# A change to a kernel

A Trainium2 kernel in raw Bass. Each change is traced through the code before it is run; then its result is given, and at the end why.

## The inputs

The reference program's inputs, by name, type and shape:

~~~text
x: float32 [1250, 1024]
src: int32 [41250]
dst: int32 [41250]
edge_weight: float32 [41250]
L0_gnn_bias: float32 [1024]
L0_mix_W_qkv: float32 [1024, 3072]
L0_mix_qn_w: float32 [1024]
L0_mix_kn_w: float32 [1024]
L0_mix_W_out: float32 [1024, 1024]
L0_mix_b_out: float32 [1024]
L0_ffn_norm_scale: float32 [1024]
L0_ffn_gate_w: float32 [1024, 8]
L0_ffn_gate_b: float32 [8]
L0_ffn_mlp1_w: float32 [8, 1024, 512]
L0_ffn_mlp1_b: float32 [8, 512]
L0_ffn_mlp2_w: float32 [8, 256, 1024]
L0_ffn_mlp2_b: float32 [8, 1024]
~~~

## The kernel

This version passes the check below. Parts that the changes do not touch are left out, as marked.

~~~python
from contextlib import ExitStack
import concourse.bass as bass
from concourse import mybir
F32 = mybir.dt.float32
F16 = mybir.dt.float16
I32 = mybir.dt.int32
U32 = mybir.dt.uint32
ALU = mybir.AluOpType
ACT = mybir.ActivationFunctionType
AX = mybir.AxisListType
ENG = mybir.EngineType
P = 128
N, D = 1250, 1024
TT = 125
NT = N // TT
KT = D // P
HEADS = 16
PAIRS = HEADS // 2
AT_UNITS = PAIRS * NT // 2
E, HID = 8, 256
BIAS = 2 * HID + D
# ... lines 22 to 29 left out
STEPS = (GROUPS + 2) * G
Q_GROUPS = GROUPS - KV_GROUPS
assert 6 < Q_GROUPS < 12
GRP = [(0, 418), (418, 416), (834, 416)]
GW = 418
AW = 2 * TT
PIECE = 2048
N_PIECE_Q, N_PIECE_O, N_PIECE_E = 4, 4, 3
PIECES = 32
EARLY = 2 * NT + 2
QUARTER = PIECE // 4
QUARTERS = 4 * (PIECES - EARLY)
assert QUARTERS == 4 * NT
BLOCKS = (2 * N + E * (P - 1)) // P
# ... lines 44 to 49 stand in the diff
B_AT = A_AT + 65536
C_AT = B_AT + 32768
S_AT = C_AT + 32768
TOP = 212800
def build_gps_layer(nc, x, src, dst, edge_weight, gnn_bias, w_qkv, qn_w, kn_w, w_flat, b_out,
                    norm_scale, gate_w, gate_b, mlp1_b, mlp2_b, out):
    scratch = lambda name, shape, dt: nc.dram_tensor(name, shape, dt, kind="Internal").ap()
    split_dram = scratch("split_dram", [2, PIECES, P, PIECE], F16)
    wg_dram = scratch("wg_dram", [2, D * D], F16)
    t_dram = scratch("t_dram", [N, D], F32)
    with ExitStack() as ctx:
        arena = ctx.enter_context(nc.sbuf_tensor("arena", [P, TOP // 4], F32))
        bank = [ctx.enter_context(nc.psum_tensor(f"bank{b}", [P, 512], F32)) for b in range(6)]
        windows = ctx.enter_context(nc.psum_tensor("windows", [P, G * P], F32))
        bank += [windows[:, 0:512], windows[:, 512:1024]]
        sem = lambda name: ctx.enter_context(nc.semaphore(name))
        def view(at, shape, dt=F32):
            size = 2 if dt == F16 else 4
            n = 1
            for s in shape:
                n *= s
            assert at % 4 == 0 and at + n * size <= TOP, (at, shape)
            v = arena[:, at // 4:at // 4 + -(-n * size // 4)]
            if dt != F32:
                v = v.bitcast(dt)
            v = v[:, 0:n]
            if len(shape) == 2:
                v = v.rearrange("p (a b) -> p a b", a=shape[0])
            if len(shape) == 3:
                v = v.rearrange("p (a b c) -> p a b c", a=shape[0], b=shape[1])
            return v
        class Place:
            def __init__(self, at, end):
                self.at, self.end = at, end
            def __call__(self, shape, dt=F32):
                n = 2 if dt == F16 else 4
                for s in shape:
                    n *= s
                v = view(self.at, shape, dt)
                self.at += -(-n // 32) * 32
                assert self.at <= self.end, (self.at, self.end)
                return v
        S = Place(S_AT, TOP)
        ident = S([P])
        ones = S([P])
        upper = S([P])
        zeros = S([P], F16)
# ... lines 97 to 115 stand in the diff
        acc_lo_part = [tail([8 * P], F16) for _ in range(6)]
        tail.at = after_q
        eps_row = tail([N])
        att = [tail([AW]) for _ in range(2)]
        quarter = [tail([QUARTER])]
        quarter_part = [tail([2, QUARTER], F16)]
        w_acc = view(C_AT, [WINDOWS * P])
        C = Place(C_AT, S_AT)
# ... lines 124 to 128 left out
        w_first = C([3]); w_last = C([3]); ends_i = C([3, 2], I32); n_win = C([3]); first = C([3])
# ... lines 130 to 135 left out
        B = Place(B_AT, C_AT)
        part = [B([2, PIECE], F16) for _ in range(2)]
        wide = stage + [p.rearrange("p a b -> p (a b)").bitcast(F32) for p in part]
        b_work = B.at
        xs = [B([D]) for _ in range(4)]
        B.at = b_work
        knw = B([D])
        kw = B([512])
        kt_ = [B([D], F16) for _ in range(2)]
# ... lines 145 to 169 stand in the diff
        arena16 = arena[:, :].bitcast(F16)
        C = Place(C_AT, S_AT)
        bias = C([3 * BIAS])
        T = C
        hb = T([2 * HID]); glu = T([HID]); lin = T([HID]); sg = T([HID]); act = T([HID])
        actT = T([2, 2, P], F16)
        blk_i = T([BLOCKS], I32); bias_i = T([BLOCKS], I32); exp_i = T([BLOCKS], I32); base_i = T([E + 1], I32)
        T2 = Place(table_at, TOP)
        rows = [T2([D]) for _ in range(2)]
        row_idx = [T2([1], I32) for _ in range(2)]
        rowT = [T2([2, KT, P], F16) for _ in range(2)]
        ysb = [T2([D]) for _ in range(2)]
        to_idx = [T2([1], I32) for _ in range(2)]
        R = Place(24576, A_AT)
        oh = [R([NT, E]) for _ in range(2)]
        both = R([NT, E]); rank = R([NT, E]); tot = R([NT, E]); pre = R([NT, E])
        cnt = R([E]); cnt_i = R([E], I32); nblk = R([E]); cum = R([E + 1])
# ... lines 187 to 192 left out
        place_hot = R([2 * NT, P], F16); block_token = R([2 * NT, BLOCKS], F16); block_hot = R([2 * NT, BLOCKS])
        R2 = Place(A_AT, A_AT + 40000)
        block_p = R2([2, 2 * NT, BLOCKS], F16); p_hl = R2([2, 2 * NT], F16)
        prob = R([2, NT]); pe_ = R([NT]); pden = R([NT]); idx_f = R([NT, E])
# ... lines 197 to 201 left out
        part_hi = sem("part_hi"); part_lo = [sem(f"part_lo{h}") for h in range(2)]; wkv_scaled = sem("wkv_scaled"); piece_done = sem("piece_done")
        part_out = [sem(f"part_out{h}") for h in range(2)]
        table_mm = sem("table_mm"); table_step = sem("table_step"); table_done = sem("table_done")
        knw_in = sem("knw_in"); qn_in = sem("qn_in"); qn_ready = sem("qn_ready"); acc_zero = sem("acc_zero")
        gate_w_ready = sem("gate_w_ready"); t_whole = sem("t_whole");
        kv_mm = sem("kv_mm"); k_sq = sem("k_sq"); kw_ready = sem("kw_ready"); k_hi = sem("k_hi")
        k_ss = sem("k_ss"); k_sd = sem("k_sd"); k_rs = sem("k_rs"); v_hi = sem("v_hi")
# ... lines 209 to 215 stand in the diff
        at_mm = sem("at_mm"); at_f = sem("at_f"); at_hi = sem("at_hi"); at_done = sem("at_done")
        acc_hi = sem("acc_hi"); acc_lo = sem("acc_lo")
        acc_out = sem("acc_out")
        wg_in = [sem(f"wg_in{h}") for h in range(2)]; wo_in = [sem(f"wo_in{h}") for h in range(2)]; mixc_in = sem("mixc_in"); mixc_ready = sem("mixc_ready")
        xm_in = [sem(f"xm_in{h}") for h in range(2)]
        xb_ready = sem("xb_ready"); mix_mm = sem("mix_mm"); x1_half = sem("x1_half")
# ... lines 222 to 242 left out
        START = 1
        class Steps:
            def __init__(self, eng, s):
                self.eng, self.s, self.base, self.n = eng, s, 0, 0
            def done(self, ins):
                self.n += 1
                ins.then_inc(self.s, 1)
                self.eng.wait_ge(self.s, self.base + self.n)
# ... lines 251 to 259 left out
        def tok(i, n=TT):
            return bass.ds(i * TT, n)
        x_rows = x.rearrange("(i p) d -> i p d", p=TT)
        t_rows = t_dram.rearrange("(i p) d -> i p d", p=TT)
        base_rows = out[0:N].rearrange("(i p) d -> i p d", p=TT)
        wkv_rows = w_qkv.rearrange("(k p) c -> k p c", p=P)
        def tile_dma(eng, to, frm, s):
            for a, b in ((0, 112), (112, TT)):
# ... lines 268 to 273 stand in the diff
            for i in range(2):
                tile_dma(sp, xs[i], x_rows[i], x_in[i])
            sp.wait_ge(edges_in, 1)
            for t_i, a in ((src_i, src), (dst_i, dst), (ew, edge_weight)):
                full = (CHUNKS - 1) * P
# ... lines 279 to 286 left out
            def load_wkv(m):
                if m >= 4:
                    sp.wait_ge(part_lo[m % 2], (m - 2) // 2)
                sp.dma_start(wide[m % 4], wkv_rows[m, :, D:3 * D]).then_inc(stage_in[m % 4], 16)
# ... lines 291 to 298 left out
            sp.dma_start(qnw, qn_w).then_inc(qn_in, 16)
# ... lines 300 to 323 left out
            def load_wq(t, h):
                if t > 0:
                    sp.wait_ge(q_mm, 6 * t + 3 * h - 3)
                for hl in range(2):
                    sp.dma_start(wq[h][:, hl].rearrange("p k c -> p (k c)"), split_dram[hl, t, :, h * D:(h + 1) * D]).then_inc(wq_in[h], 16)
            def load_wo(hl):
                for m in range(N_PIECE_O):
                    sp.dma_start(wo[:, hl, 2 * m:2 * m + 2, :], split_dram[hl, N_PIECE_Q + m].rearrange("p (k c) -> p k c", c=D)).then_inc(wo_in[hl], 16)
            def load_wg():
                for half in range(2):
                    for hl in range(2):
                        sp.dma_start(wg[:, hl, :, half * 512:half * 512 + 512],
                                     wg_dram[hl].rearrange("(k p c) -> p k c", p=P, c=D)[:, :, half * 512:half * 512 + 512]).then_inc(wg_in[half], 16)
            for h in range(2):
                sp.wait_ge(part_out[h], 32 * N_PIECE_Q // 2)
            load_wq(0, 0)
            store(EARLY - 2, 0)
            sp.wait_ge(kv_mm, 4 * NT)
            load_wq(0, 1)
            store(EARLY - 1, 1)
            for h in range(2):
                sp.wait_ge(part_out[h], 32 * EARLY // 2)
            load_wo(0)
            load_wq(1, 0)
            load_wq(1, 1)
            load_wq(2, 0)
            wg_win = wg_dram.rearrange("l (w m c) -> l m w c", m=P, c=P)
            for k in range(KT):
                sp.wait_ge(acc_lo, k + 1)
                for hl, part_ in enumerate((acc_hi_part[:, k, :], acc_lo_part[k])):
                    sp.dma_start(wg_win[hl, :, 8 * k:8 * k + 8, :], part_.rearrange("p (w c) -> p w c", c=P)).then_inc(acc_out, 16)
                if k == 3:
# ... lines 356 to 363 stand in the diff
            sp.dma_start(gate_f, gate_w).then_inc(mixc_in, 16)
            sp.wait_ge(q_mm, 21)
            sp.dma_start(gate_bias, gate_b.partition_broadcast(P)).then_inc(mixc_in, 16)
            def load_expert(e, s):
                w1, w2 = eslot[e % 3]
                m = N_PIECE_Q + N_PIECE_O + N_PIECE_E * e
                for hl in range(2):
                    for to, n in ((w1[:, hl, 0:PIECE], 0), (w1[:, hl, PIECE:2 * PIECE], 1), (w2[:, hl, :], 2)):
                        sp.dma_start(to, split_dram[hl, m + n]).then_inc(s, 16)
# ... lines 373 to 379 stand in the diff
                    sp.wait_ge(quarter_lo, 8 * t + j - 1)
                    apart(sp)
                m, c = divmod(j, 4)
                sp.dma_start(quarter[j % 2], w_flat[bass.ds(EARLY + 2 * t + m, 1), :, c * QUARTER:(c + 1) * QUARTER].rearrange("o p c -> (o p) c")).then_inc(quarter_in[j % 2], 16)
            def quarter_store(t, j):
                sp.wait_ge(quarter_lo, 8 * t + j + 1)
                apart(sp)
                m, c = divmod(j, 4)
                for hl in range(2):
                    sp.dma_start(split_dram[hl, bass.ds(EARLY + 2 * t + m, 1), :, c * QUARTER:(c + 1) * QUARTER].rearrange("o p c -> (o p) c"),
                                 quarter_part[j % 2][:, hl, :]).then_inc(quarter_out[j % 2], 16)
            def next_quarters(t, a, b, last=False):
                for j in range(a, b):
# ... lines 393 to 395 left out
                    elif not last:
# ... lines 397 to 426 left out
            def load_bias(e, s):
                at = e % 3 * BIAS
# ... lines 429 to 460 left out
        def _(pool):
            st = Steps(pool, pool_step)
            for s in (at_done,):
                pool.sem_inc(s, START)
# ... lines 465 to 483 left out
            for tile_, v in ((eps_x, EPS_LN / (SX * SX)), (eps_k, EPS_Q * 65536.0), (eps_den, 64e-12 * EPS_Q),
# ... lines 485 to 487 left out
            with pool.Fori(0, KT // 4) as t:
                for b in (1, 3):
                    m = 4 * t + b
                    pool.wait_ge(part_hi, m + 1)
                    pool.tensor_tensor(wkv[:, 1, bass.ds(m, 1), :].rearrange("p o c -> p (o c)"), wide[b],
                                       wkv[:, 0, bass.ds(m, 1), :].rearrange("p o c -> p (o c)"), ALU.subtract).then_inc(part_lo[1], 1)
# ... lines 494 to 510 stand in the diff
            pool.tensor_tensor(bias_b, bias_b, tm[1], ALU.add).then_inc(mixc_ready, 1)
            pool.wait_ge(mixc_ready, 1)
            def mix_in(i, h, t):
                pool.wait_ge(xm_in[h], 32 * (t + 1))
                pool.tensor_tensor(xm[h][0:TT], xm[h][0:TT], bias_b[0:TT], ALU.add).then_inc(xb_ready, 1)
            def mix_out(i, h):
                pool.wait_ge(xn2_ready, i + 1)
                pool.tensor_tensor(xm[h][0:TT], xm[h][0:TT], xn2[0:TT], ALU.add).then_inc(base_ready, 1)
# ... lines 519 to 525 left out
            with pool.Fori(1, NT // 2 - 1) as t:
# ... lines 527 to 587 left out
        def _(pe):
# ... lines 589 to 593 left out
            for r in range(3):
                for q in range(r):
                    pe.matmul(bank[0][:, r:r + 1], ones[0:rows_of[q], :], n_win[0:rows_of[q], q:q + 1], start=(q == 0), stop=False)
                mm = pe.matmul(bank[0][:, r:r + 1], upper[0:rows_of[r], :], n_win[0:rows_of[r], r:r + 1], start=(r == 0), stop=True)
            mm.then_inc(table_mm, 1)
            pe.wait_ge(table_step, 2)
            def table_column(c):
                for r in range(3):
                    n = rows_of[r]
                    lhs, rhs = (ones[0:n, :], win_pick) if c == 3 else ((key_c, lo_c, ew)[c][0:n, r, :], pick)
                    mm = pe.matmul(bank[4 + c][:, 0:STEPS], lhs, rhs[0:n, r, :], start=(r == 0), stop=(r == 2))
                mm.then_inc(table_mm, 1)
            def xt_tile(i, h, x):
                pe.wait_ge(xn_ready, i + 1)
                pe.wait_ge(xt_done, i + 1)
                for k in range(KT):
                    mm = pe.transpose(bank[2 * h + k // 4][:, (k % 4) * TT:(k % 4 + 1) * TT], x[0:TT, k * P:(k + 1) * P], ident[0:TT, 0:TT])
# ... lines 611 to 626 left out
            def kv_unit(i, b, c0):
                for k in range(KT):
                    for n, (l, r) in enumerate(((0, 0), (0, 1), (1, 0))):
                        mm = pe.matmul(bank[b][0:TT, :], xt[:, l, k, tok(i)], wkv[:, r, k, c0:c0 + 512],
                                       start=(k == 0 and n == 0), stop=(k == KT - 1 and n == 2))
                mm.then_inc(kv_mm, 1)
            def kv_sums():
                for p in range(PAIRS):
                    for l, r in ((0, 0), (0, 1), (1, 0)):
                        mm = pe.matmul(bank[3 + p // 3][:, (p % 3) * 130:(p % 3) * 130 + 129], kt_[l][0:TT, p * P:(p + 1) * P],
                                       vt_[r][0:TT, p, 0:129], start=False, stop=False, skip_group_check=True)
                mm.then_inc(kv_used, 1)
            def steps(n, h):
                _, slot = nc.values_load_multi_w_load_instructions(
# ... lines 641 to 643 left out
                pe.wait_ge(acc_done, START + n)
                for half in range(2):
                    pe.matmul(bank[6 + half], zeros, xt[:, 0, 0, 0:512], start=True, stop=False, skip_group_check=True)
                for j in range(G):
# ... lines 648 to 650 left out
                    mm = pe.matmul(o, key_lo, lo, start=False, stop=False, skip_group_check=True)
                mm.then_inc(step_mm, 1)
            def kv_tile(i, first=False):
                kv_unit(i, 0, 0)
                if not first:
# ... lines 656 to 662 left out
                pe.wait_ge(kw_ready, 2 * i + 2)
                kv_unit(i, 1, 1536)
                steps(4 * i + 3, 1)
            kv_tile(0, True)
            with pe.Fori(1, NT) as i:
# ... lines 668 to 674 stand in the diff
                    if g == 0:
                        pe.wait_ge(wq_in[h], 32 * (t + 1))
                    pe.wait_ge(q_evac, START + 6 * t + (max(u - 2, 0) if isinstance(t, int) and t == 0 else u - 2))
                    for k in range(KT):
                        for c, (l, r) in enumerate(((0, 0), (1, 0), (0, 1))):
                            mm = pe.matmul(bank[u % 3][:, 0:n], wq[h][:, l, k, :], xt[:, r, k, a:a + n],
                                           start=(k == 0 and c == 0), stop=(k == KT - 1 and c == 2))
# ... lines 682 to 735 stand in the diff
                    if h == 0:
# ... lines 737 to 750 stand in the diff
                    mm = pe.transpose(bank[4 + k // 4][:, (k % 4) * TT:(k % 4 + 1) * TT], tm[h][0:TT, k * P:(k + 1) * P], ident[0:TT, 0:TT])
                mm.then_inc(tt_psum, 1)
            def gate_logits(i):
                pe.wait_ge(tt_done, i + 1)
                pe.wait_ge(gate_done, START + i)
                for k in range(KT):
                    for c, (l, r) in enumerate(((0, 0), (0, 1), (1, 0))):
                        mm = pe.matmul(bank[6][0:TT, 0:E], tt[:, l, k, :], gate_hl[:, r, k * E:(k + 1) * E],
                                       start=(k == 0 and c == 0), stop=(k == KT - 1 and c == 2))
                mm.then_inc(gate_mm, 1)
            gate_tile(0, 0)
            pe.wait_ge(gate_w_ready, 1)
            with pe.Fori(1, NT // 2 - 1) as t:
# ... lines 764 to 778 left out
            pe.matmul(bank[1][:, 0:NT * E], ones[0:TT, :], both[0:TT].rearrange("p a b -> p (a b)"), start=True, stop=True).then_inc(route_mm, 1)
            pe.wait_ge(slots_ready, 1)
            for u in range(2 * NT):
                mm = pe.matmul(bank[4][:, 0:BLOCKS], place_hot[0:TT, u, :], block_token[0:TT, u, :], start=(u == 0), stop=(u == 2 * NT - 1))
            mm.then_inc(token_mm, 1)
            pe.wait_ge(probs_ready, 1)
            for u in range(2 * NT):
                for c in range(2):
                    mm = pe.matmul(bank[1][:, 0:BLOCKS], place_hot[0:TT, u, :], block_p[0:TT, c, u, :], start=(u == 0 and c == 0), stop=(u == 2 * NT - 1 and c == 1))
            mm.then_inc(prob_mm, 1)
            def row_T(b, s, q):
                pe.wait_ge(row_in[s], 16 * (q + 1))
                for k in range(KT):
                    mm = pe.transpose(bank[2 + 2 * s + k // 4][:, (k % 4) * P:(k % 4 + 1) * P], rows[s][:, k * P:(k + 1) * P], ident)
                mm.then_inc(rt_psum, 1)
            def up(b, s, off, half):
# ... lines 795 to 797 left out
                for k in range(4 * half, 4 * half + 4):
                    for c, (l, r) in enumerate(((0, 0), (0, 1), (1, 0))):
                        mm = pe.matmul(bank[6][:, :], rowT[s][:, l, k, :], arena16[:, bass.ds(off + (r * KT + k) * 512, 512)],
# ... lines 801 to 803 left out
            def act_T(b):
                pe.wait_ge(act_ready, b + 1)
                for k in range(2):
                    mm = pe.transpose(bank[7][:, k * P:(k + 1) * P], act[:, k * P:(k + 1) * P], ident)
                mm.then_inc(at_psum, 1)
            def down(b):
# ... lines 810 to 812 left out
                for half in range(2):
                    for k in range(2):
                        for c, (l, r) in enumerate(((0, 0), (0, 1), (1, 0))):
                            mm = pe.matmul(bank[half][:, :], actT[:, l, k, :], arena16[:, bass.ds(off + 8192 + r * 2048 + k * D + half * 512, 512)],
# ... lines 817 to 841 left out
        def _(act_e):
# ... lines 843 to 873 left out
            def piece_hi(t, h):
# ... lines 875 to 877 left out
                a_.activation(part[h][:, 0, :], stage[h], ACT.Copy, scale=SW).then_inc(part_hi, 1)
# ... lines 879 to 882 left out
            def k_half(i, c):
                a_.wait_ge(kv_mm, 4 * i + c + 1)
                a_.activation(junk[0:TT], bank[c][0:TT, :], ACT.Square, accum_out=tiny[0:TT, c:c + 1]).then_inc(k_sq, 1)
                a_.wait_ge(kw_ready, 2 * i + c + 1)
                a_.activation(kt_[0][0:TT, c * 512:(c + 1) * 512], kw[0:TT], ACT.Relu).then_inc(k_hi, 1)
            def v_half(i, c):
                a_.wait_ge(kv_mm, 4 * i + 3 + c)
                a_.activation(vt_[0][0:TT, 4 * c:4 * c + 4, 0:P], bank[2 - c][0:TT, :].rearrange("p (a b) -> p a b", b=P),
                              ACT.Copy, scale=tiny[0:TT, 4:5]).then_inc(v_hi, 1)
            def kv_tile(i, t, h):
# ... lines 893 to 896 left out
                a_.activation(tiny[0:TT, 3:4], tiny[0:TT, 2:3], ACT.Sqrt, bias=eps_k[0:TT], scale=2.0 ** -20).then_inc(k_sd, 1)
                a_.wait_ge(k_rs, i + 1)
                v_half(i, 0)
                piece_hi(1 + 2 * t + h, 1)
                v_half(i, 1)
# ... lines 902 to 936 stand in the diff
                a_.activation(eps_row[:, GRP[g][0]:sum(GRP[g])], bank[g][:, 0:GRP[g][1]], ACT.Sqrt, bias=eps_den, scale=64e-12 / D).then_inc(eps_ready, 1)
# ... lines 938 to 944 stand in the diff
                a_.wait_ge(stat2_ready, 2 * i + 2)
                a_.activation(tiny[0:TT, 1:2], tiny[0:TT, 0:1], ACT.Sqrt, bias=eps_t[0:TT], scale=1.0 / (ST * ST)).then_inc(sd2_ready, 1)
            def tt_copy(i):
                a_.wait_ge(tt_psum, i + 1)
                a_.wait_ge(gate_mm, START + i)
                for b in range(2):
                    a_.activation(tt[:, 0, 4 * b:4 * b + 4, :], bank[4 + b][:, 0:4 * TT].rearrange("p (k n) -> p k n", n=TT), ACT.Copy).then_inc(tt_hi, 1)
            def quarter_split(t, j):
                a_.wait_ge(quarter_in[j % 2], 16 * (4 * t + j // 2 + 1))
                if not (isinstance(t, int) and t == 0 and j < 2):
                    a_.wait_ge(quarter_out[j % 2], 32 * (4 * t + j // 2))
                a_.activation(quarter_part[j % 2][:, 0, :], quarter[j % 2], ACT.Copy, scale=SW).then_inc(quarter_hi, 1)
            def mix_period(i, h, t, attend=True, last=False):
# ... lines 958 to 1033 left out
        def _(v):
# ... lines 1035 to 1049 left out
            for c, col in ((0, 0), (1, P - 1)):
                ins = v.tensor_scalar(ends_i[:, :, c], dst_i[:, :, col], 4, None, ALU.logical_shift_right)
# ... lines 1052 to 1062 left out
            for r in range(3):
                st.done(v.tensor_scalar(pick[:, r, :], step_iota, first[:, r:r + 1], None, ALU.is_ge))
                st.done(v.scalar_tensor_tensor(pick[:, r, :], step_iota, past[:, r:r + 1], pick[:, r, :], ALU.is_lt, ALU.mult))
                ins = v.scalar_tensor_tensor(win_pick[:, r, :], step_iota, shift[:, r:r + 1], pick[:, r, :], ALU.add, ALU.mult)
# ... lines 1067 to 1091 left out
            def xt_lo(i, h):
                for b in range(2):
                    v.wait_ge(xt_hi, 2 * i + b + 1)
                    ins = v.tensor_tensor(xt[:, 1, 4 * b:4 * b + 4, tok(i)], bank[2 * h + b][:, 0:4 * TT].rearrange("p (k n) -> p k n", n=TT),
# ... lines 1096 to 1131 left out
            def accumulate(n, s):
                _, at = nc.values_load_multi_w_load_instructions(
# ... lines 1134 to 1150 left out
            def v_half(i, c):
                v.wait_ge(v_hi, 2 * i + c + 1)
                v.scalar_tensor_tensor(vt_[1][0:TT, 4 * c:4 * c + 4, 0:P], bank[2 - c][0:TT, :].rearrange("p (a b) -> p a b", b=P),
                                       tiny[0:TT, 4:5], vt_[0][0:TT, 4 * c:4 * c + 4, 0:P], ALU.mult, ALU.subtract).then_inc(v_lo, 1)
            def kv_tile(i):
                v.wait_ge(kv_used, START + i)
# ... lines 1157 to 1160 left out
                v.tensor_tensor(tiny[0:TT, 2:3], tiny[0:TT, 0:1], tiny[0:TT, 1:2], ALU.add).then_inc(k_ss, 1)
                v.wait_ge(k_sd, i + 1)
                st.done(v.reciprocal(tiny[0:TT, 4:5], tiny[0:TT, 3:4]))
                st.done(v.tensor_scalar(tiny[0:TT, 5:6], tiny[0:TT, 4:5], SX * SW, None, ALU.mult))
                st.done(v.tensor_scalar(vt_[0][0:TT, :, P], ones[0:TT, 0:PAIRS], tiny[0:TT, 5:6], None, ALU.mult))
                v.scalar_tensor_tensor(vt_[1][0:TT, :, P], ones[0:TT, 0:PAIRS], tiny[0:TT, 5:6], vt_[0][0:TT, :, P], ALU.mult, ALU.subtract).then_inc(k_rs, 1)
# ... lines 1167 to 1172 left out
            for h in range(2):
                piece_lo(0, h)
            v.wait_ge(acc_zero, 1)
            v.wait_ge(knw_in, 16)
            with v.Fori(0, NT) as i:
# ... lines 1178 to 1234 stand in the diff
            v.wait_ge(mixc_in, 80)
            st.done(v.tensor_scalar(gate_hl[:, 0, :], gate_f, SW, None, ALU.mult))
            v.scalar_tensor_tensor(gate_hl[:, 1, :], gate_f, SW, gate_hl[:, 0, :], ALU.mult, ALU.subtract).then_inc(gate_w_ready, 1)
            def add_half(i, h, half):
                c = slice(half * 512, half * 512 + 512)
                o = bank[6 + half] if isinstance(i, int) and i == 0 else bank[half]
                v.wait_ge(xb_ready, i + 1)
                v.wait_ge(mix_mm, 2 * i + half + 1)
                v.scalar_tensor_tensor(xm[h][0:TT, c], o[0:TT, :], 1.0 / (SX * SW), xm[h][0:TT, c], ALU.mult, ALU.add).then_inc(x1_half, 1)
            def mix_norm(i, t, h):
# ... lines 1245 to 1253 left out
                v.tensor_scalar(xn2[0:TT], xm[h][0:TT], ln_mv[0:TT, h, 0:1], ln_rs[0:TT, h, :], ALU.subtract, ALU.mult).then_inc(xn2_ready, 1)
# ... lines 1255 to 1258 left out
                v.scalar_tensor_tensor(tm[h][0:TT], xn2[0:TT], tiny[0:TT, 2:3], scale_b[0:TT], ALU.mult, ALU.mult).then_inc(t_ready, 1)
            def tt_lo(i):
                for b in range(2):
                    v.wait_ge(tt_hi, 2 * i + b + 1)
                    ins = v.tensor_tensor(tt[:, 1, 4 * b:4 * b + 4, :], bank[4 + b][:, 0:4 * TT].rearrange("p (k n) -> p k n", n=TT),
# ... lines 1264 to 1322 left out
            for i in range(NT):
                ins = v.max(top_v[0:TT, i, :], logits[0:TT, i, :])
            st.done(ins)
            for i in range(NT):
                ins = v.max_index(top_i[0:TT, i, :], top_v[0:TT, i, :], logits[0:TT, i, :])
# ... lines 1328 to 1330 left out
            for c in range(2):
                ins = v.tensor_tensor(oh[c][0:TT], e_iota[0:TT], idx_f[0:TT, :, c:c + 1].to_broadcast([TT, NT, E]), ALU.is_equal)
# ... lines 1333 to 1360 left out
            for c in range(2):
                st.done(v.tensor_tensor(flat(oh[c][0:TT]), flat(oh[c][0:TT]), flat(rank[0:TT]), ALU.mult))
                ins = v.tensor_reduce(slot_f[0:TT, c * NT:(c + 1) * NT], oh[c][0:TT], AX.X, ALU.add)
# ... lines 1364 to 1372 left out
            for c in range(2):
                ins = v.tensor_tensor(block_token[0:TT, c * NT:(c + 1) * NT], block_hot[0:TT, c * NT:(c + 1) * NT],
# ... lines 1375 to 1387 left out
            for c in range(2):
                ins = v.tensor_tensor(block_p[0:TT, c], block_hot[0:TT], p_hl[0:TT, c, :].unsqueeze(2).to_broadcast([TT, 2 * NT, BLOCKS]), ALU.mult)
# ... lines 1390 to 1393 left out
            def row_lo(b, s):
                for q in range(2):
                    v.wait_ge(rt_hi, 2 * b + q + 1)
                    ins = v.tensor_tensor(rowT[s][:, 1, 4 * q:4 * q + 4, :], bank[2 + 2 * s + q][:, :].rearrange("p (k n) -> p k n", n=P),
                                          rowT[s][:, 0, 4 * q:4 * q + 4, :], ALU.subtract)
                ins.then_inc(rt_done, 1)
            def swiglu(b):
                at = v.value_load(bias_i[0:1, bass.ds(b, 1)], min_val=0, max_val=2 * BIAS)
# ... lines 1402 to 1414 left out
            def evac_y(b, s):
                at = v.value_load(bias_i[0:1, bass.ds(b, 1)], min_val=0, max_val=2 * BIAS)
# ... lines 1417 to 1419 left out
                for half in range(2):
                    ins = v.scalar_tensor_tensor(ysb[s][:, half * 512:half * 512 + 512], bank[half][:, :], 1.0 / (SX * SW),
# ... lines 1422 to 1449 left out
def kernel(**inputs):
# ... lines 1451 to 1457 left out
    wo = a["L0_mix_W_out"].reshape(N_PIECE_O, 2, P, D).transpose(0, 2, 1, 3).reshape(N_PIECE_O, P, PIECE)
# ... lines 1459 to 1476 left out
~~~

## The check

Each version is built for the chip and then run in the instruction-level simulator with its race detector on. The run must end, and the outputs must be finite and agree with the reference within bounds. A version can fail by a data race, a semaphore race, a deadlock, NaN or inf, wrong values, a read of memory that it has not written, or a refusal by the build. The simulator fills memory that was never written with NaN and refuses most reads of bytes that still belong to an earlier tile. The race detector takes semaphore waits and drains, with what follows from them, as order. Queue order serves between TensorE's matmuls and transposes, except in the row-tile case below; on another engine it does not order a compute instruction's write after an earlier compute instruction's read, whatever the distance. It also counts as data races, when nothing orders them, two engines on one PSUM bank and 32-partition quadrant, reads included; two matmuls from different row tiles of one tiling mode into one bank and quadrant; and two Pool instructions in which different Q7 cores both read or both write the same 16 partitions, the cores being counted from each operand's start partition. A wait on an engine's compute instruction covers its earlier compute instructions. Most reads of SBUF or PSUM bytes last written under another tensor's name are refused, padding included.

## Change 1, to the kernel above

~~~diff
--- before.py
+++ after.py
@@ -44,6 +44,9 @@
 SX = 32.0
 SW = 256.0
 ST = 16.0
+SKV = 256.0
+SQ = 128.0
+FOLD = SX / (SQ * SKV)
 EPS_LN, EPS_Q, EPS_T = 1e-5, 1e-6, 1e-5
 XNT_AT = 0
 A_AT = 40000
@@ -97,19 +100,22 @@
         col_iota = S([P, 2], F16)
         eps_x = S([1]); eps_k = S([1]); eps_den = S([1]); eps_b = S([1]); eps_t = S([1])
         qnw = S([KT])
+        ks_sum = S([PAIRS]); ks_inv = S([PAIRS])
         ln_st = S([2, 12]); ln_mv = S([2, 2]); ln_sd = S([2, 1]); ln_rs = S([2, 1]); tiny = S([8])
         table_at = S.at
         key16 = S([STEPS], F16); lo16 = S([STEPS], F16); whi = S([STEPS], F16); wlo = S([STEPS], F16)
         slot_at = S([STEPS], I32); base_at = S([GROUPS + 2], I32)
         one_hot = [S([3, G * P], F16) for _ in range(2)]
+        stage_at = S.at
         stage = [S([PIECE]) for _ in range(2)]
         wq_first = S([2, KT, P], F16)
         xt = view(XNT_AT, [2, KT, N], F16)
         wkv = view(A_AT, [2, KT, 2048], F16)
-        ut = view(A_AT, [2, KT, N], F16)
+        ut = view(A_AT, [KT, N])
+        ut16 = view(A_AT, [KT, 2 * NT // 2, AW], F16)
         tail = Place(A_AT + 40000, A_AT + 65536)
-        kvb = [tail([PAIRS, P], F16) for _ in range(2)]
-        ksb = [tail([PAIRS, P], F16) for _ in range(2)]
+        kvn = tail([PAIRS, P])
+        kvt = tail([2, PAIRS * P], F16)
         head_mask = tail([P])
         after_q = tail.at
         wq = [wq_first, tail([2, KT, P], F16)]
@@ -145,25 +151,25 @@
         vt_ = [B([PAIRS, 130], F16) for _ in range(2)]
         junk = B([512], F16)
         B.at = b_work
-        u32 = [B([GW]) for _ in range(2)]
-        usq = [B([GW]) for _ in range(2)]
-        qss = B([3, GW])
-        ksf = B([PAIRS])
         acc_lo_part += [B([8 * P], F16) for _ in range(2)]
         wo = view(B_AT, [2, KT, D], F16)
         acc_hi_part = view(table_at, [WINDOWS // 8, 8 * P], F16)
         T = Place(table_at, TOP)
         xm = [T([D]) for _ in range(2)]
+        tm = [T([D]) for _ in range(2)]
         xn2 = T([D])
-        tm = [T([D]) for _ in range(2)]
         tt = T([2, KT, TT], F16)
+        logits = T([NT, E]); top_v = T([NT, E]); top_i = T([NT, E], U32)
+        quarter.append(T([QUARTER]))
+        quarter_part.append(T([2, QUARTER], F16))
+        after_quarter = T.at
         bias_b = T([D]); scale_b = T([D])
         gate_f = T([KT * E])
-        logits = T([NT, E]); top_v = T([NT, E]); top_i = T([NT, E], U32)
         gate_hl = T([2, KT * E], F16)
         gate_bias = T([E])
-        quarter.append(T([QUARTER]))
-        quarter_part.append(T([2, QUARTER], F16))
+        Q = Place(stage_at, after_quarter)
+        usq = [Q([GW]) for _ in range(2)]
+        qss = Q([3, GW])
         wg = view(C_AT, [2, KT, D], F16)
         slot_off = [B_AT, XNT_AT, A_AT + 40000]
         eslot = [(view(o, [2, KT * 512], F16), view(o + 16384, [2, 2 * D], F16)) for o in slot_off]
@@ -209,7 +215,8 @@
         v_lo = sem("v_lo"); kv_used = sem("kv_used")
         hot_ready = sem("hot_ready"); hot_key = sem("hot_key"); step_mm = sem("step_mm"); acc_done = sem("acc_done")
         dve_step = sem("dve_step"); act_step = sem("act_step"); pool_step = sem("pool_step")
-        kvb_zero = sem("kvb_zero"); kvb_ready = sem("kvb_ready"); kvf_hi = sem("kvf_hi")
+        kv_zero = sem("kv_zero"); kvn_ready = sem("kvn_ready"); kvt_psum = sem("kvt_psum"); kvt_hi = sem("kvt_hi"); kvt_ready = sem("kvt_ready")
+        qk_ready = sem("qk_ready"); q_sq = sem("q_sq"); m_mm = sem("m_mm"); m_hi = sem("m_hi"); m_done = sem("m_done")
         wq_in = [sem(f"wq_in{h}") for h in range(2)]
         q_mm = sem("q_mm"); q_evac = sem("q_evac"); q_split = sem("q_split")
         eps_mm = sem("eps_mm"); eps_ready = sem("eps_ready")
@@ -268,6 +275,8 @@
                 eng.dma_start(to[a:b], frm[a:b]).then_inc(s, 16)
         def row_of(rows3, i):
             return rows3[bass.ds(i, 1)].rearrange("o p d -> (o p) d")
+        def folds(u):
+            return range(8 * u // 3, 8 * (u + 1) // 3)
         block = ctx.enter_context(nc.Block())
         @block.sync
         def _(sp):
@@ -356,8 +365,9 @@
                     load_wq(2, 1)
             load_wq(3, 0)
             sp.wait_ge(acc_out, 16 * 2 * KT)
+            load_wo(1)
+            load_wq(3, 1)
             load_wg()
-            load_wq(3, 1)
             sp.dma_start(bias_b, gnn_bias.partition_broadcast(P)).then_inc(mixc_in, 16)
             sp.dma_start(tm[1], b_out.partition_broadcast(P)).then_inc(mixc_in, 16)
             sp.dma_start(scale_b, norm_scale.partition_broadcast(P)).then_inc(mixc_in, 16)
@@ -373,7 +383,6 @@
             tile_dma(sp, xm[0], x_rows[0], xm_in[0])
             tile_dma(sp, xm[1], x_rows[1], xm_in[1])
             sp.wait_ge(eps_mm, 3)
-            load_wo(1)
             sp.dma_start(out[N:N + P, :], x[0:P, :]).then_inc(spare_in, 16)
             def quarter_ask(t, j):
                 if not (isinstance(t, int) and t == 0 and j < 2):
@@ -494,17 +503,17 @@
             pool.wait_ge(table_done, 1)
             pool.memset(w_acc, 0.0).then_inc(acc_zero, 1)
             pool.wait_ge(kv_mm, 4 * NT)
-            for t_ in kvb:
-                pool.memset(t_, 0.0).then_inc(kvb_zero, 1)
+            pool.memset(kvn, 0.0).then_inc(kv_zero, 1)
             pool.wait_ge(kv_used, START + NT)
-            pool.memset(qss, 0.0).then_inc(kvb_zero, 1)
+            pool.wait_ge(piece_done, EARLY)
+            pool.memset(qss, 0.0).then_inc(kv_zero, 1)
             st.done(pool.memset(head_mask, 0.0))
             for a in (0, 64):
-                pool.memset(head_mask[a:a + 64, a:a + 64], 1.0).then_inc(kvb_zero, 1)
+                pool.memset(head_mask[a:a + 64, a:a + 64], 1.0).then_inc(kv_zero, 1)
             def attend_lo(j, g, unit):
                 pool.wait_ge(at_hi, unit + 1)
-                pool.tensor_tensor(ut[:, 1, j, bass.ds(g * AW, AW)], att[j % 2], ut[:, 0, j, bass.ds(g * AW, AW)],
-                                   ALU.subtract).then_inc(at_done, 1)
+                pool.tensor_tensor(ut16[:, j, bass.ds(2 * g + 1, 1), :].rearrange("p o n -> p (o n)"), att[j % 2],
+                                   ut16[:, j, bass.ds(2 * g, 1), :].rearrange("p o n -> p (o n)"), ALU.subtract).then_inc(at_done, 1)
             for j in range(PAIRS):
                 attend_lo(j, 0, j)
             pool.wait_ge(mixc_in, 80)
@@ -668,7 +677,23 @@
                 kv_tile(i)
             pe.wait_ge(v_lo, 2 * NT)
             kv_sums()
-            def q_units(t, groups=0):
+            def kv_turn():
+                pe.wait_ge(kvn_ready, 1)
+                for p in range(PAIRS):
+                    mm = pe.transpose(bank[3 + p // 4][:, (p % 4) * P:(p % 4 + 1) * P], kvn[:, p, :], ident)
+                mm.then_inc(kvt_psum, 1)
+            def wo_fold(n):
+                k, half = divmod(n, 2)
+                if n == 0:
+                    pe.wait_ge(kvt_ready, 1)
+                    for hl in range(2):
+                        pe.wait_ge(wo_in[hl], 16 * N_PIECE_O)
+                if n >= 3:
+                    pe.wait_ge(m_done, n - 2)
+                for c, (l, r) in enumerate(((0, 0), (0, 1), (1, 0))):
+                    mm = pe.matmul(bank[3 + n % 3][:, :], kvt[:, l, k * P:(k + 1) * P], wo[:, r, k, half * 512:half * 512 + 512], start=(c == 0), stop=(c == 2))
+                mm.then_inc(m_mm, 1)
+            def q_units(t, groups=0, first=False, last=False):
                 for u in range(6):
                     h, g = divmod(u, 3)
                     a, n = GRP[g]
@@ -682,54 +707,56 @@
                     mm.then_inc(q_mm, 1)
                     if u < groups:
                         steps(KV_GROUPS + 6 * t + u, u % 2)
-            q_units(0, 6)
+                    if first and u == 2:
+                        kv_turn()
+                    if last:
+                        for n in folds(u):
+                            wo_fold(n)
+            q_units(0, 6, first=True)
             q_units(1, Q_GROUPS - 6)
-            with pe.Fori(2, KT // 2) as t:
-                q_units(t)
+            q_units(2)
+            q_units(3, last=True)
             def attend_unit(j, g, unit):
-                o = bank[2 + j % 2]
                 pe.wait_ge(at_f, START + (max(unit - 1, 0) if isinstance(unit, int) else unit - 1))
-                if isinstance(unit, int) and unit == 0:
-                    pe.wait_ge(kvb_ready, 1)
-                for at, w in ((0, kvb), (256, ksb)):
-                    for c, (l, r) in enumerate(((0, 0), (1, 0), (0, 1))):
-                        mm = pe.matmul(o[:, at:at + AW], w[l][:, j, :], ut[:, r, j, bass.ds(g * AW, AW)], start=(c == 0), stop=(c == 2))
-                mm.then_inc(at_mm, 1)
-            def mix_part(i, o, m, half, a, b):
-                a_, w_ = ((xt, wg), (ut, wo))[m]
+                pe.matmul(bank[2 + j % 2][:, 0:AW], head_mask, ut[:, j, bass.ds(g * AW, AW)], start=True, stop=True).then_inc(at_mm, 1)
+            def graph_part(i, o, half, a, b):
                 c0 = half * 512
                 for k in range(a, b):
                     for c, (l, r) in enumerate(((0, 0), (0, 1), (1, 0))):
-                        mm = pe.matmul(o[half][0:TT, :], a_[:, l, k, tok(i)], w_[:, r, k, c0:c0 + 512],
-                                       start=(m == 0 and k == 0 and c == 0), stop=(m == 1 and k == KT - 1 and c == 2))
-                if m == 1 and b == KT:
+                        pe.matmul(o[half][0:TT, :], xt[:, l, k, tok(i)], wg[:, r, k, c0:c0 + 512], start=(k == 0 and c == 0), stop=False)
+            def attend_part(t, h, o, half, a, b):
+                c0 = half * 512
+                for k in range(a, b):
+                    for c, (l, r) in enumerate(((0, 0), (0, 1), (1, 0))):
+                        mm = pe.matmul(o[half][0:TT, :], ut16[:, k, bass.ds(2 * t + l, 1), h * TT:(h + 1) * TT].rearrange("p o n -> p (o n)"),
+                                       wo[:, r, k, c0:c0 + 512], start=False, stop=(k == KT - 1 and c == 2))
+                if b == KT:
                     mm.then_inc(mix_mm, 1)
             pe.wait_ge(acc_done, START + GROUPS)
             pe.wait_ge(wg_in[0], 32)
-            mix_part(0, bank[6:8], 0, 0, 0, 4)
-            pe.wait_ge(q_split, START + 6 * KT)
+            graph_part(0, bank[6:8], 0, 0, 4)
+            pe.wait_ge(q_split, START + 3 * KT)
             pe.wait_ge(q_evac, START + 3 * KT)
             for g in range(3):
                 pe.matmul(bank[g][:, 0:GRP[g][1]], ones, qss[:, g, 0:GRP[g][1]], start=True, stop=True).then_inc(eps_mm, 1)
-            mix_part(0, bank[6:8], 0, 0, 4, 8)
+            graph_part(0, bank[6:8], 0, 4, 8)
             pe.wait_ge(eps_ready, 3)
+            pe.wait_ge(m_done, 2 * KT)
             pe.wait_ge(wg_in[1], 32)
             ahead = [(0, 1, 0), (0, 1, 4), (1, 0, 0), (1, 0, 4), (1, 1, 0), (1, 1, 4)]
             for j in range(PAIRS):
                 attend_unit(j, 0, j)
                 if j < len(ahead):
                     i, half, k = ahead[j]
-                    mix_part(i, (bank[6:8], bank[0:2])[i], 0, half, k, k + 4)
-            for hl in range(2):
-                pe.wait_ge(wo_in[hl], 16 * N_PIECE_O)
+                    graph_part(i, (bank[6:8], bank[0:2])[i], half, k, k + 4)
             pe.wait_ge(at_done, START + PAIRS)
             for i, half, j, j2 in ((0, 0, 0, 1), (0, 1, 2, None), (1, 0, 3, 4), (1, 1, 5, None)):
                 o = (bank[6:8], bank[0:2])[i]
                 attend_unit(j, 1, PAIRS + j)
-                mix_part(i, o, 1, half, 0, 4)
+                attend_part(0, i, o, half, 0, 4)
                 if j2 is not None:
                     attend_unit(j2, 1, PAIRS + j2)
-                mix_part(i, o, 1, half, 4, 8)
+                attend_part(0, i, o, half, 4, 8)
             def mix_tile(i, h, t, attend=True):
                 for half in range(2):
                     pe.wait_ge(x1_half, 2 * i - 1 + half)
@@ -737,14 +764,14 @@
                         attend_unit(6 + half, t, PAIRS * t + 6 + half)
                     elif attend:
                         attend_unit(2 + half, t + 1, PAIRS * (t + 1) + 2 + half)
-                    mix_part(i, bank[0:2], 0, half, 0, KT)
+                    graph_part(i, bank[0:2], half, 0, KT)
                 if h == 0:
                     pe.wait_ge(at_done, START + PAIRS * (t + 1))
                 for half in range(2):
                     if attend:
                         j = 4 * h + half
                         attend_unit(j, t + 1, PAIRS * (t + 1) + j)
-                    mix_part(i, bank[0:2], 1, half, 0, KT)
+                    attend_part(t, h, bank[0:2], half, 0, KT)
             def gate_tile(i, h):
                 pe.wait_ge(t_ready, i + 1)
                 for k in range(KT):
@@ -902,35 +929,38 @@
             with a_.Fori(0, NT // 2) as t:
                 for h in range(2):
                     kv_tile(2 * t + h, t, h)
-            a_.wait_ge(kv_used, START + NT)
-            a_.wait_ge(kvb_zero, 5)
-            for b in range(3):
-                n = min(3, PAIRS - 3 * b)
-                for r0 in (0, 64):
-                    ins = a_.activation(kvb[0][r0:r0 + 64, 3 * b:3 * b + n, r0:r0 + 64],
-                                        bank[3 + b][r0:r0 + 64, 0:390].rearrange("p (a b) -> p a b", b=130)[:, 0:n, r0:r0 + 64], ACT.Copy, scale=2.0 ** -12)
-            ins.then_inc(kvf_hi, 1)
-            a_.wait_ge(qn_ready, 1)
+            def kvt_copy():
+                a_.wait_ge(kvt_psum, 1)
+                for b in range(2):
+                    a_.activation(kvt[:, 0, 4 * b * P:4 * (b + 1) * P], bank[3 + b][:, :], ACT.Copy).then_inc(kvt_hi, 1)
+            def fold_hi(n):
+                k, half = divmod(n, 2)
+                a_.wait_ge(m_mm, n + 1)
+                a_.activation(wo[:, 0, k, half * 512:half * 512 + 512], bank[3 + n % 3][:, :], ACT.Copy, scale=FOLD).then_inc(m_hi, 1)
+            a_.wait_ge(qk_ready, 1)
             def acc_part_hi(k):
                 a_.activation(acc_hi_part[:, k, :], w_acc[:, k * D:(k + 1) * D], ACT.Copy).then_inc(acc_hi, 1)
-            def q_turn(t, split=False):
+            def q_turn(t, first=False, split=False, last=False):
                 for u in range(6):
                     h, g = divmod(u, 3)
                     a, n = GRP[g]
                     a_.wait_ge(q_mm, 6 * t + u + 1)
-                    a_.wait_ge(q_split, START + 2 * (6 * t + (max(u - 1, 0) if isinstance(t, int) and t == 0 else u - 1)))
-                    a_.activation(usq[u % 2][:, 0:n], bank[u % 3][:, 0:n], ACT.Square, scale=1.0 / (SX * SW)).then_inc(act_step, 1)
-                    a_.activation(ut[:, 0, bass.ds(2 * t + h, 1), a:a + n].rearrange("p o n -> p (o n)"), bank[u % 3][:, 0:n], ACT.Relu,
-                                  scale=qnw[:, bass.ds(2 * t + h, 1)])
-                    a_.activation(u32[u % 2][:, 0:n], bank[u % 3][:, 0:n], ACT.Relu, scale=qnw[:, bass.ds(2 * t + h, 1)]).then_inc(q_evac, 1)
+                    a_.wait_ge(q_split, START + max(6 * t + u - 1, 0))
+                    a_.activation(usq[u % 2][:, 0:n], bank[u % 3][:, 0:n], ACT.Square, scale=1.0 / (SX * SW)).then_inc(q_sq, 1)
+                    a_.activation(ut[:, 2 * t + h, a:a + n], bank[u % 3][:, 0:n], ACT.Relu, scale=ks_sum[:, 2 * t + h:2 * t + h + 1]).then_inc(q_evac, 1)
+                    if first and u == 3:
+                        kvt_copy()
+                    if last:
+                        for m in folds(u):
+                            fold_hi(m)
                     if split and u >= 3:
                         a_.wait_ge(acc_done, START + GROUPS)
                         for k in range(3 * u - 9, min(3 * u - 6, KT)):
                             acc_part_hi(k)
-            q_turn(0)
+            q_turn(0, first=True)
             q_turn(1, split=True)
-            with a_.Fori(2, KT // 2) as t:
-                q_turn(t)
+            q_turn(2)
+            q_turn(3, last=True)
             a_.wait_ge(acc_out, 16 * 2 * KT)
             for g in range(3):
                 a_.wait_ge(eps_mm, g + 1)
@@ -938,7 +968,7 @@
             def attend_hi(j, g, unit):
                 a_.wait_ge(at_f, START + unit + 1)
                 apart(a_)
-                a_.activation(ut[:, 0, j, bass.ds(g * AW, AW)], att[j % 2], ACT.Copy).then_inc(at_hi, 1)
+                a_.activation(ut16[:, j, bass.ds(2 * g, 1), :].rearrange("p o n -> p (o n)"), att[j % 2], ACT.Copy).then_inc(at_hi, 1)
             def mix_sqrt(i, h):
                 a_.wait_ge(stat2_ready, 2 * i + 1)
                 a_.activation(ln_sd[0:TT, h, :], ln_mv[0:TT, h, 1:2], ACT.Sqrt, bias=eps_b[0:TT]).then_inc(sd2_ready, 1)
@@ -1178,57 +1208,69 @@
                 st.enter(i, 5)
                 kv_tile(i)
             st.leave(NT)
-            def kv_split():
-                v.wait_ge(kvf_hi, 1)
+            def key_sums():
+                v.wait_ge(kv_used, START + NT)
                 for b in range(3):
                     n = min(3, PAIRS - 3 * b)
-                    sums = bank[3 + b][:, 0:390].rearrange("p (a b) -> p a b", b=130)[:, 0:n, :]
+                    ins = v.tensor_scalar(ks_sum[:, 3 * b:3 * b + n], bank[3 + b][:, 0:390].rearrange("p (a b) -> p a b", b=130)[:, 0:n, P], 2.0 ** -12, 1e-30,
+                                          ALU.mult, ALU.max)
+                st.done(ins)
+                st.done(v.reciprocal(ks_inv, ks_sum))
+                v.tensor_tensor(ks_sum, ks_sum, qnw, ALU.mult).then_inc(qk_ready, 1)
+                st.done(v.tensor_scalar(ks_inv, ks_inv, SKV * 2.0 ** -12, None, ALU.mult))
+                v.wait_ge(kv_zero, 4)
+                for b in range(3):
+                    n = min(3, PAIRS - 3 * b)
                     for r0 in (0, 64):
-                        v.scalar_tensor_tensor(kvb[1][r0:r0 + 64, 3 * b:3 * b + n, r0:r0 + 64], sums[r0:r0 + 64, :, r0:r0 + 64], 2.0 ** -12,
-                                               kvb[0][r0:r0 + 64, 3 * b:3 * b + n, r0:r0 + 64], ALU.mult, ALU.subtract)
-                    ins = v.tensor_scalar(ksf[:, 3 * b:3 * b + n], sums[:, :, P], 2.0 ** -12, None, ALU.mult)
-                st.done(ins)
-            def ks_hi():
-                for p in range(PAIRS):
-                    ins = v.tensor_scalar(ksb[0][:, p, :], head_mask, ksf[:, p:p + 1], None, ALU.mult)
-                st.done(ins)
-            def ks_lo():
-                for p in range(PAIRS):
-                    ins = v.scalar_tensor_tensor(ksb[1][:, p, :], head_mask, ksf[:, p:p + 1], ksb[0][:, p, :], ALU.mult, ALU.subtract)
-                ins.then_inc(kvb_ready, 1)
+                        ins = v.tensor_tensor(kvn[r0:r0 + 64, 3 * b:3 * b + n, r0:r0 + 64],
+                                              bank[3 + b][r0:r0 + 64, 0:390].rearrange("p (a b) -> p a b", b=130)[:, 0:n, r0:r0 + 64],
+                                              ks_inv[r0:r0 + 64, 3 * b:3 * b + n].unsqueeze(2).to_broadcast([64, n, 64]), ALU.mult)
+                ins.then_inc(kvn_ready, 1)
+            def kvt_lo():
+                for b in range(2):
+                    c = slice(4 * b * P, 4 * (b + 1) * P)
+                    v.wait_ge(kvt_hi, b + 1)
+                    ins = v.tensor_tensor(kvt[:, 1, c], bank[3 + b][:, :], kvt[:, 0, c], ALU.subtract)
+                ins.then_inc(kvt_ready, 1)
+            def fold_lo(n):
+                k, half = divmod(n, 2)
+                c = slice(half * 512, half * 512 + 512)
+                v.wait_ge(m_hi, n + 1)
+                v.scalar_tensor_tensor(wo[:, 1, k, c], bank[3 + n % 3][:, :], FOLD, wo[:, 0, k, c], ALU.mult, ALU.subtract).then_inc(m_done, 1)
             def acc_part_lo(k):
                 v.wait_ge(acc_hi, k + 1)
                 v.tensor_tensor(acc_lo_part[k], w_acc[:, k * D:(k + 1) * D], acc_hi_part[:, k, :], ALU.subtract).then_inc(acc_lo, 1)
             def q_unit(t, u):
-                h, g = divmod(u, 3)
-                a, n = GRP[g]
-                v.wait_ge(q_evac, START + 6 * t + u + 1)
-                v.tensor_tensor(ut[:, 1, bass.ds(2 * t + h, 1), a:a + n].rearrange("p o n -> p (o n)"), u32[u % 2][:, 0:n],
-                                ut[:, 0, bass.ds(2 * t + h, 1), a:a + n].rearrange("p o n -> p (o n)"), ALU.subtract).then_inc(q_split, 1)
-                v.wait_ge(q_split, START + 2 * (6 * t + u))
+                g = u % 3
+                n = GRP[g][1]
+                v.wait_ge(q_sq, 6 * t + u + 1)
+                v.wait_ge(q_split, START + 6 * t + u)
                 v.tensor_tensor(qss[:, g, 0:n], qss[:, g, 0:n], usq[u % 2][:, 0:n], ALU.add).then_inc(q_split, 1)
-            def q_turn(t, groups=0, first=False, split=False):
+            def q_turn(t, groups=0, first=False, split=False, last=False):
                 for u in range(6):
                     if u < groups:
                         accumulate(KV_GROUPS + 6 * t + u, u % 2)
                     q_unit(t, u)
-                    if first and u in (1, 3, 4):
-                        (kv_split, ks_hi, ks_lo)[u // 2]()
+                    if first and u == 3:
+                        kvt_lo()
                     if split and u >= 3:
                         for k in range(3 * u - 9, min(3 * u - 6, KT)):
                             acc_part_lo(k)
-            v.wait_ge(kvb_zero, 5)
+                    if last:
+                        for n in folds(u):
+                            fold_lo(n)
+            key_sums()
             q_turn(0, 6, first=True)
             q_turn(1, Q_GROUPS - 6, split=True)
-            with v.Fori(2, KT // 2) as t:
-                q_turn(t)
+            q_turn(2)
+            q_turn(3, last=True)
             def attend_unit(j, g, unit):
                 o, a = bank[2 + j % 2], att[j % 2]
                 v.wait_ge(at_mm, unit + 1)
                 v.wait_ge(at_done, START + (max(unit - 1, 0) if isinstance(unit, int) else unit - 1))
-                st.done(v.tensor_tensor(a, o[:, 256:256 + AW], eps_row[:, bass.ds(g * AW, AW)], ALU.add))
+                st.done(v.tensor_tensor(a, o[:, 0:AW], eps_row[:, bass.ds(g * AW, AW)], ALU.add))
                 st.done(v.reciprocal(a, a))
-                v.scalar_tensor_tensor(a, o[:, 0:AW], SX, a, ALU.mult, ALU.mult).then_inc(at_f, 1)
+                v.scalar_tensor_tensor(a, ut[:, j, bass.ds(g * AW, AW)], SQ, a, ALU.mult, ALU.mult).then_inc(at_f, 1)
             v.wait_ge(eps_ready, 3)
             for j in range(PAIRS):
                 attend_unit(j, 0, j)
~~~

### Trace

1. Hunks in order.
- Constants SKV, SQ, FOLD.
- S gains ks_sum and ks_inv. `stage_at` is named. ut becomes fp32 with the fp16 overlay ut16. kvn and kvt replace kvb and ksb.
- B loses u32, usq, qss and ksf. T is reordered. usq and qss move to a new Place Q at stage_at.
- Semaphores: kv_zero, kvn_ready, kvt_*, q_sq, m_*, qk_ready.
- `folds` is added.
- SP: load_wo(1) moves to just after the acc_out wait, and load_wg now follows load_wq(3, 1).
- Pool: memsets of kvn, qss and head_mask; attend_lo on ut16.
- PE: kv_turn, wo_fold, a single attend matmul, graph_part and attend_part.
- ACT: kvt_copy, fold_hi, a shorter q_turn.
- DVE: key_sums, kvt_lo, fold_lo, a shorter q_unit and attend_unit.

2. Are kvn and kvt safe in tail? kvn is 4096 bytes, kvt 4096, head_mask 512, total 8704, the same as the old kvb, ksb and mask. These bytes were wkv, and Pool waits `kv_mm, 4 * NT` first. wq[1] and six acc_lo_part end at 25088 of 25536. Fits and is ordered.

3. Does the in-place ut16 overlay clobber unread ut? Row k of ut is 1250 fp32 = 5000 bytes, and ut16 row k is 10 x 250 fp16 = 5000 bytes. Block g covers bytes 1000g to 1000g+1000 in both. The DVE reads `ut[:, j, bass.ds(g * AW, AW)]` and increments at_f; attend_hi waits `at_f, START + unit + 1` before writing slot 2g, and Pool waits at_hi before slot 2g+1. The PE read precedes at_mm, which the DVE awaited. Closed.

4. Does the fold pipeline hang or race? folds gives 0-1, 2-4, 5-7, 8-9, 10-12, 13-15: sixteen. wo_fold(3) waits m_done 1 before reusing bank 3; wo_fold(15) waits 13. fold_hi waits m_mm n+1, so overwriting wo[:, 0, k, half] follows the reads of that slice. fold_lo waits m_hi. wo_fold(0) needs wo_in[1], issued before load_wq(3, 1), whose wait is q_mm 18, the end of t=2. No cycle. load_wo(1) covers B_AT+16384 onward, where acc_lo_part[6] and [7] sit; `sp.wait_ge(acc_out, 16 * 2 * KT)` closes that.

5. kv_turn: banks 3 and 4 are rewritten only after kvn_ready, hence after the DVE reads of the key/value sums. kvt_lo increments kvt_ready, which wo_fold(0) awaits before it reuses bank 3. kv_zero reaches 1 (kvn) + 1 (qss) + 2 (mask) = 4, matching `v.wait_ge(kv_zero, 4)`. Ordered.

6. Do usq and qss meet live data at stage_at? They take 2 x 1696 + 5024 = 8416 bytes, over stage[0] and the start of stage[1]. ACT waits qk_ready, a DVE increment after every kv tile. Pool waits `piece_done, EARLY` before the qss memset; the increment of piece_done is left out, so that count is taken as named. acc_hi_part is 16384 bytes from table_at. With four steps per kv tile, GROUPS is at least 40 + 7 = 47, so STEPS is at least 392. The tables then take 4 x 800 + 1568 + 224 + 12288 = 17280, so stage_at lies past acc_hi_part.

7. T after the reorder, offsets from table_at:
- xm 0 to 8192, tm 8192 to 16384, xn2 to 20480, tt (4000 bytes) to 24480;
- logits, top_v, top_i to 25440; quarter[1] to 27488; quarter_part[1] to 29536;
- bias_b 29536 to 33632; scale_b 33632 to 37728; gate_f to 37984; gate_hl to 38240; gate_bias to 38272.

Build limit: S_AT = 171072, leaving 41728. table_at is 2784 into S (1792 + 512 + 160 + 32 + 64 + 96 + 4 x 32). The T end is 41056, which fits. Q ends at most at 17664 + 8416 = 26080, below 29536.

8. Where is wq_first against these? It starts at stage_at + 16384. GROUPS = 47 gives 33664; GROUPS = 51 (Q_GROUPS below 12) gives 17664 + 16384 = 34048. It is 4096 bytes long. Even with STEPS at a full bank of 512, the tables are about 18720 bytes and wq_first would start near 35104. So scale_b, 33632 to 37728, covers part of wq_first for every allowed GROUPS, and gate_f overlaps its end too. In the old order scale_b ended at 32672 and gate_f at 32928, below wq_first; gate_bias, at 34144, reached into it, which fits the wait for q_mm 21 in front of only that load.

9. Is the scale_b load ordered after the last use of wq[0] = wq_first? SP's sequence is: load_wq(3, 0), waiting q_mm 6*3+0-3 = 15; acc_out 256; load_wo(1); load_wq(3, 1), waiting q_mm 6*3+3-3 = 18; load_wg; bias_b; tm[1]; `sp.dma_start(scale_b, norm_scale.partition_broadcast(P))`; gate_f; only then `sp.wait_ge(q_mm, 21)`. load_wg contains no wait.

With q_mm at 18, PE is only entering t=3. Units u = 0, 1, 2 have h = 0, and each matmul reads `wq[h][:, l, k, :]` with h = 0, completing at q_mm 19, 20 and 21. The scale_b write may land in the middle.

10. Could another wait order it? acc_out stems from q_turn(1), far earlier. SP never waits on wq_in[0], and its last q_mm wait so far, 18, is met before PE's own wq_in[0] wait for t=3, so even the DMAs of load_wq(3, 0) into the same bytes are unordered with scale_b. The Trainium skill's DMA page states that DMAs on one queue are not ordered and that only the completion semaphore gives order. Both a write against PE reads and a write against a write remain open.

11. Remaining places. tm[1] at 12288 to 16384 overlaps one_hot and acc_hi_part, both drained through acc_out. bias_b ends at 33632, 32 bytes below the lowest wq_first start. xn2, tt and the logits are written after the eps stage has consumed qss. attend reads bank 2 or 3 after q_evac and m_done. These hold.

12. Weighing: no build or deadlock fault appears. The unordered scale_b and gate_f writes into wq_first exist on every schedule as a missing order, and a race detector should report them before corrupted query weights could show as wrong values. The forecast is a data race on the wq_first bytes.

Verdict before the run: it fails with a data race (chance of passing: 4 in 100).

### Result

The version failed with a data race.

~~~text
RaceCondition: Single-core race (core 0)
WRITE(arena) without proper synchronization with prior op READ(arena) which is PE instruction #2626, but this WRITE is only synchronized with PE instructions through #2623. The current op is SDMA packets on HWDGE queue of SP (qSPDynamicHW) engines 0,1,2,3,4,5,6,7,8,9,10,11,12,13,14,15 (#154 on engine 0).
Prior Instruction I-3417 :  PE Matmult out=[dt.float32@bank0_set:[[512, 128], [1, 418]]] in=[dt.float16@arena_set+10000:[[106400, 128], [1, 418]], dt.float16@arena_set+103856:[[106400, 128], [1, 128]]] start_tensor_calc=False stop_tensor_calc=False tile_size=(128, 128) tile_position=(0, 0) 
Current Instruction I-250 :  SP DMACopy out=[dt.float32@arena_set+51872:[[53200, 128], [1, 1024]]] in=[dt.float32@in_norm_scale_set:[[0, 128], [1, 1024]]] queue=qSPDynamicHW mode=Copy oob_is_err=True cce_op=AluOpType.bypass single_packet=False ant_dge_precooked=True  update:S[mixc_in]+=16
~~~

## Trying a fix

Step 9 found it: I-250 writes `scale_b` (1024 fp32 at +51872, 33632 bytes past table_at) over a `wq_first` slice at fp16 +103856, read by I-3417, unit 0 of t=3. `wait_ge(q_mm, 21)` must precede both `scale_b` and `gate_f`.

~~~diff
--- before.py
+++ after.py
@@ -371,7 +371,7 @@
             sp.dma_start(bias_b, gnn_bias.partition_broadcast(P)).then_inc(mixc_in, 16)
             sp.dma_start(tm[1], b_out.partition_broadcast(P)).then_inc(mixc_in, 16)
+            sp.wait_ge(q_mm, 21)
             sp.dma_start(scale_b, norm_scale.partition_broadcast(P)).then_inc(mixc_in, 16)
             sp.dma_start(gate_f, gate_w).then_inc(mixc_in, 16)
-            sp.wait_ge(q_mm, 21)
             sp.dma_start(gate_bias, gate_b.partition_broadcast(P)).then_inc(mixc_in, 16)
             def load_expert(e, s):
~~~

The last reads of wq[0] end at q_mm 21, and those reads follow the wq_in[0] wait, so both earlier reads and loads are covered. bias_b ends at 33632, below wq_first at 33856. mixc_in still reaches 80. PE needs only the wq and wo loads issued before the moved wait, so no cycle arises. A fault hidden behind the first one, in the overlays or the scaling, remains the main risk. Chance of passing: 83 in 100.

The patched version passed the check.

The patched version passed the check, so the moved wait cures the race on `scale_b`; it was not run on a chip. The order for `gate_f` rests on the same wait and on the overlap in the layout, since no run tested it alone. The patch gives up issuing `scale_b` and `gate_f` while units 0 to 2 of t=3 run. The reordered `T` and the rest of the change stay.

## Why change 1 failed

The rule that decides the case, that a write needs a wait covering another engine's earlier reads, comes from the message. In the kernel before the change `scale_b` and `gate_f` ended below `wq_first`; of these three loads only `gate_bias` reached in, and the wait guarded it. A chip could be harmed: the Trainium skill's overview page calls unsynced concurrent access to the same memory a real hazard, and the DMA could replace weights before they are read.

The trace in hindsight. Steps 8 and 9 decided it: the overlap, then the wait of 18 against reads that end at 21. Step 8's "about 18720 bytes and wq_first would start near 35104" is 32 too high: with 512 steps the tables take 4096 + 2048 + 256 + 12288 = 18688, so the start is 35072, and the overlap stands. The message fits GROUPS = 49, which puts `wq_first` at 33856 from `table_at`, and agrees with step 7's 2784 and 33632. `gate_f`, 37728 to 37984, also overlaps the end at 37952, as step 8 held; the message does not name it, and the patched version orders it too. The DMA-against-DMA pair of step 10 is likewise unnamed and closed there, through the `wq_in[0]` wait in front of PE's reads. Step 6 rested on left-out `piece_done` lines; the pass bears it out for the checker.

To carry over. When a layout is reordered, compute the new byte range of each buffer, and check that the waits in front of its first write, with what follows from them, cover the earlier reads and writes of whatever held those bytes. A wait that used to guard only one later load may now be too late.
